# A change to a kernel

A Trainium2 kernel in raw Bass. Each change is traced through the code before it is run; then its result is given, and at the end why.

## The inputs

From the reference program:

~~~python
kernel_name = 'mk_gnn_ffn_d1_gnn_r8_3ebd99'
~~~

The reference program's inputs, by name, type and shape:

~~~text
x: float32 [6250, 256]
src: int32 [206250]
dst: int32 [206250]
edge_weight: float32 [206250]
L0_gnn_W6: float32 [256, 256]
L0_gnn_b6: float32 [256]
L0_gnn_W7: float32 [256, 256]
L0_gnn_b7: float32 [256]
L0_gnn_Wp: float32 [256, 256]
L0_gnn_bp: float32 [256]
L0_ffn_gamma: float32 [256]
L0_ffn_beta: float32 [256]
L0_ffn_Wr: float32 [256, 8]
L0_ffn_br: float32 [8]
L0_ffn_W1: float32 [8, 256, 512]
L0_ffn_b1: float32 [8, 512]
L0_ffn_W2: float32 [8, 512, 256]
L0_ffn_b2: float32 [8, 256]
~~~

## The kernel

This version passes the check below. Parts that the changes do not touch are left out, as marked.

~~~python
from contextlib import ExitStack
import concourse.bass as bass
from concourse import mybir
F32 = mybir.dt.float32
BF16 = mybir.dt.bfloat16
I32 = mybir.dt.int32
U32 = mybir.dt.uint32
ALU = mybir.AluOpType
ACT = mybir.ActivationFunctionType
AX_X = mybir.AxisListType.X
RMAX = bass.bass_isa.ReduceOp.max
P = 128
TG = 8
TS = 1
TI = 2
TQ = 2
WIN = 32
GROWS = 64
GPI = 8
RING = 4
OH_RING = 3
X_LOADS = 5
STATS_FROM = 3
PT = 2
ACT_TILES = 2
NEWTON = 3
RSQRT_MAGIC = 0x5F3759DF
CHUNKS = 24
CT = 30
DT = CHUNKS * CT
TW = 7
LOOP_GROUPS = 96
STEP_FROM = 3
GROUP_AT = [7 * s + 2 for s in range(GPI)]
COMBINE_AFTER = 3
EARLY_PAIRS, LOOP_PAIRS, TAIL_FROM = 9, 22, 4
MERGED_PAIRS = 10, 11
PAIR_SLOTS, PAIR_EVERY = 4, 3
CAP = 6400
# ... lines 40 to 46 stand in the diff
def ceil_div(a, b):
    return -(-a // b)
class Links:
    def __init__(self, eng, sem):
        self.eng, self.sem, self.base, self.n = eng, sem, 0, 0
    def at(self, base):
        self.base, self.n = base, 0
        return self
    def __call__(self, ins, wait=None):
        self.n += 1
        ins.then_inc(self.sem, 1)
        if wait:
            wait(self.eng, self.sem, self.base + self.n)
        else:
            self.eng.wait_ge(self.sem, self.base + self.n)
def gnn_moe_kernel(nc, A):
    x, src, dst, ew = A["x"], A["src"], A["dst"], A["edge_weight"]
    out = A["out"]
    N, D = A["n_nodes"], x.shape[1]
    E8 = src.shape[1]
    NG = A["n_groups"]
    NE = A["n_experts"]
    H = A["hidden"]
    KD = D // P
    HC = H // P
    NIT = E8 // (TG * GPI)
    FULL, REM = NG // GPI, NG % GPI
    NPAIR = ceil_div(N, PT * P)
    NB = NPAIR * PT
    XB_ALL = ceil_div(N, P)
    NPASS = ceil_div(N, WIN)
    GALL = E8 // TG
    NQ = E8 // TQ
    ROW = D + 1
    LAST = N - (NPAIR - 1) * PT * P
    AWID = P + TW
    KEYS = XB_ALL * TW
    MID = KEYS // 2
    G0 = DT // TG
    L1_GROUPS = NG - G0
    TAIL = L1_GROUPS - LOOP_GROUPS
    ZROWS = NB * P + P
    assert KD == 2 and D == 256 and NE == 8 and HC == 4
    assert NPAIR == FULL and NIT == FULL + 1 and 0 < LAST <= P
    assert N + P <= CAP and (2 * N + NE * (P - 1)) // P == BLOCKS
    assert DT % TG == 0 and XB_ALL == NB - 1 and TAIL > 0 and LOOP_GROUPS * 2 == CHUNKS * GPI
    XB = NB // X_LOADS
    with ExitStack() as ctx:
        def sb(name, shape, dt=F32):
            return ctx.enter_context(nc.sbuf_tensor(name, shape, dt))
        def sem(name):
            return ctx.enter_context(nc.semaphore(name))
        def sems(name, n):
            return [sem(f"{name}{i}") for i in range(n)]
        table = [nc.dram_tensor(f"table{i}", (XB_ALL * P, ROW), F32, kind="Internal").ap() for i in range(2)]
        zsum = [nc.dram_tensor(f"zsum{i}", (ZROWS, ROW), F32, kind="Internal").ap() for i in range(2)]
        rows_of = nc.dram_tensor("rows_of", (GALL * P, TG * ROW), F32, kind="Internal").ap()
        chunks = nc.dram_tensor("chunks", (CHUNKS * P, XB_ALL * AWID), F32, kind="Internal").ap()
        FILL, TRASH = NE * CAP, NE * CAP + P
        sorted_x = nc.dram_tensor("sorted_x", (TRASH + PT * P, PAY), F32, kind="Internal").ap()
        acc = nc.dram_tensor("acc", (NB * P, D), F32, kind="Internal").ap()
        w_sb = sb("w_sb", [P, E8])
        rel = sb("rel", [P, E8])
        src_i = sb("src_i", [P, E8], I32)
        s_all = sb("s_all", [P, RING * TG * WIN])
        s_mat = s_all[:, :].rearrange("p (r t w) -> p r t w", r=RING, t=TG)
        zs = sb("zs", [P, ROW])
        zc = sb("zc", [GROWS, 2, ROW])
        zcd = sb("zcd", [P, 2, ROW])
        zk = sb("zk", [P, ROW])
        ccol = sb("ccol", [P, GALL])
        csel = sb("csel", [P, GALL])
        cseld = sb("cseld", [P, CHUNKS])
        bg_i = sb("bg_i", [P, GALL], I32)
        bc_i = sb("bc_i", [P, CHUNKS], I32)
        off_i = sb("off_i", [P, DT], I32)
        w7 = sb("w7", [P, KD, D])
        cols = sb("cols", [P, 4 * KD + NE * HC])
        b6c, b7c, gac, bec = (cols[:, KD * i:KD * (i + 1)] for i in range(4))
        b1c = cols[:, 4 * KD:]
# ... lines 127 to 337 left out
        z_in = [sems(f"z_in{L}_", 2) for L in range(2)]
# ... lines 339 to 345 left out
        b2_mm, acc_ready, acc_stored, place_links, placed, mask_links = (
            sem(n) for n in ("b2_mm", "acc_ready", "acc_stored", "place_links", "placed", "mask_links"))
        sent = sem("sent")
# ... lines 349 to 369 left out
        def bc_mid(ap, n):
            return ap.unsqueeze(1).broadcast_to([P, n, ap.shape[-1]])
        def bc_in(ap, n):
            return ap.unsqueeze(2).broadcast_to([P, ap.shape[-1], n])
        def tiles(ap, it, s):
            return ap[:, bass.ds(it * (GPI * TG) + s * TG, TG)]
        def pair_rows(t, b):
            return t[bass.ds(b * (PT * P), PT * P), :].rearrange("(t p) n -> p t n", p=P)
        PAIRS_FROM = STATS_FROM + X_LOADS
        ONES = 2 * (FULL - PAIRS_FROM) - NPAIR
        NORM_SLOT, XT_SLOT, PRODUCT_SLOT, FEAT_SLOT = (0, 3), (3, 6), (2, 5), (5, 7)
        assert 0 <= ONES
        def degree_iterations(eng, f, between=None):
            with eng.Fori(0, STATS_FROM) as it:
                f(it, None, [])
            with eng.Fori(STATS_FROM, PAIRS_FROM) as it:
                f(it, it - STATS_FROM, [])
            if between:
                between()
            with eng.Fori(PAIRS_FROM, PAIRS_FROM + ONES) as it:
                f(it, None, [it - PAIRS_FROM])
            def twos(it):
                first = it * 2 - (2 * PAIRS_FROM + ONES)
                f(it, None, [first, first + 1])
            with eng.Fori(PAIRS_FROM + ONES, FULL - 1) as it:
                twos(it)
            twos(FULL - 1)
        def wait_apart(eng, sem_, value):
            if not isinstance(value, int):
                eng.compute_val(value)
            eng.wait_ge(iota_made, 3)
            eng.wait_ge(sem_, value)
        def flag(eng):
            eng.wait_ge(setup_done, SETUP_DONE)
            return eng.value_load(bad_i[0:1, 0:1], min_val=0, max_val=1)
        def chunk_slot(it, u):
            return 2 * it - 1 + u // CT, u % CT - STEP_FROM
        STEPS = CT - 4
        ZERO_BEHIND = (8, 16, 23, STEPS - 1)
        SLICES = len(ZERO_BEHIND)
        def first_of_step(step):
            return XB_ALL * step // STEPS
        def slice_bounds(i):
            return first_of_step(ZERO_BEHIND[i - 1] + 1) if i else 0, first_of_step(ZERO_BEHIND[i] + 1)
        LATE_PAIR = LOOP_PAIRS + 1
        TURNS = TAIL - TAIL_FROM
        TAIL_PAIRS = [range(0)] * TAIL_FROM + [range(LATE_PAIR * k // TURNS, LATE_PAIR * (k + 1) // TURNS)
                                               for k in range(TURNS)]
        LAST_STEPS = [STEPS * k // TAIL_FROM for k in range(TAIL_FROM + 1)] + [STEPS] * TURNS
        def all_passes(eng, L, f, before, between, after):
            with eng.Fori(0, NPASS) as w:
                before(w)
                with eng.Fori(0, GALL) as g:
                    f[0](g, w * GALL + g + L * NPASS * GALL)
                between(w)
                with eng.Fori(0, GALL) as g:
                    f[1](g, w * GALL + g + L * NPASS * GALL)
                after(w)
        def tiles_of(ap, g):
            return ap[:, bass.ds(g * TG, TG)]
        DENSE_PAIRS, GROUP_PAIRS = range(MERGED_PAIRS[0]), range(MERGED_PAIRS[-1] + 1, NPAIR)
        def tiles_before(row):
            return ceil_div(row * NG * TG, N)
        def chunks_for(b):
            return ceil_div(tiles_before((b + 1) * PT * P) + CT // 2, CT)
        def groups_for(b):
            return min(ceil_div(tiles_before((b + 1) * PT * P) + 2 * TG - DT, TG), L1_GROUPS)
        SLOT_STEPS = [STEPS * j // 4 for j in range(5)]
        def pair_from(b):
            if b in DENSE_PAIRS:
                return 4 * chunks_for(b) + 1
            return 4 * CHUNKS + 2 if b in MERGED_PAIRS else groups_for(b)
        def pair_starts():
            slot, starts = 0, []
            for b in sorted(range(NPAIR), key=lambda b: (pair_from(b), b)):
                slot = max(slot, pair_from(b))
                starts.append((slot, b))
                slot += PAIR_EVERY
            return starts
        STARTS = pair_starts()
# ... lines 450 to 455 stand in the diff
                f(n, c if c < CHUNKS else None, j, n if n < L1_GROUPS else None, STAGES_AT[n])
        def blocks_of(b):
            return 1 if isinstance(b, int) and b == NPAIR - 1 else PT
        @block.sync
        def _(sp):
            sp.dma_start(src_i[:, :], src).then_inc(src_in, 16)
            sp.dma_start(w_sb[:, :], ew).then_inc(w_in, 16)
            for i in range(X_LOADS):
                rows = x[i * XB * P:(i + 1) * XB * P, :].rearrange("(t p) n -> p t n", p=P)
                sp.wait_ge(dve_setup, 1)
                sp.dma_start(x_all[:, i * XB:(i + 1) * XB], rows).then_inc(x_in, 16)
            for t, a in ((w6, A["W6"]), (w7[:], A["W7"])):
                sp.dma_start(t, a.rearrange("(k p) n -> p k n", p=P)).then_inc(consts_in, 16)
            for t, a in ((b6c, A["b6"]), (b7c, A["b7"]), (gac, A["gamma"]), (bec, A["beta"]), (b1c, A["b1"])):
                sp.dma_start(t, a).then_inc(consts_in, 16)
            zero_rows = zrow[:, 0, 0, :]
            def zero_fill(L, first):
                sp.dma_start(zsum[L][first, :], zero_rows).then_inc(z_stored[L], 16)
            sp.wait_ge(zero_made, 1)
            for L in range(2):
                for i in range(TAIL_FILLS):
                    zero_fill(L, slice(ZROWS - (i + 1) * P, ZROWS - i * P))
            end, bulk = E8 - 1, P - 16
            again = ([(dst_l, dst)],
                     [(prev_l[1:bulk + 1, :], dst[0:bulk, :]), (prev_l[bulk + 1:P, :], dst[bulk:P - 1, :]),
                      (prev_l[0:1, 1:], dst[P - 1:P, 0:end])],
                     [(next_l[0:bulk, :], dst[1:bulk + 1, :]), (next_l[bulk:P - 1, :], dst[bulk + 1:P, :]),
                      (next_l[P - 1:P, 0:end], dst[0:1, 1:]), (next_l[P - 1:P, end:], dst[P - 1:P, end:])],
                     [(ewn_l[0:bulk, :], ew[1:bulk + 1, :]), (ewn_l[bulk:P - 1, :], ew[bulk + 1:P, :]),
                      (ewn_l[P - 1:P, 0:end], ew[0:1, 1:]), (ewn_l[P - 1:P, end:], ew[P - 1:P, end:])],
                     [(tmin_l, dst[0:1, :].broadcast_to([P, E8]))],
                     [(tmax_l, dst[P - 1:P, :].broadcast_to([P, E8]))])
            for i, loads in enumerate(again):
                sp.wait_ge(f_norm, ceil_div((i + 1) * E8, PT * D))
                for t, a in loads:
                    sp.dma_start(t, a).then_inc(late_in, 16)
            for i in range(TABLE0_PARTS):
                first, last = i * XB, min((i + 1) * XB, XB_ALL)
                sp.wait_ge(xp_scaled, i + 1)
                sp.dma_start(table[0][first * P:last * P, :].rearrange("(h p) n -> p h n", p=P),
                             xp[:, first:last]).then_inc(table_in[0], 16)
            def store_group(L, n):
                m = L * L1_GROUPS + n
                base = sp.value_load(bg_i[0:1, G0 + n:G0 + n + 1], min_val=0, max_val=ZROWS - GROWS)
                sp.wait_ge(zc_ready, m + 1)
                sp.wait_ge(z_stored[L], n * 16 + 16 * ZERO_FILLS[L])
                sp.dma_start(zsum[L][bass.ds(base, GROWS), :], zc[:, m % 2]).then_inc(z_stored[L], 16)
            def chunk_base(c):
                return sp.value_load(bc_i[0:1, c:c + 1], min_val=0, max_val=ZROWS - 2 * P)
            def store_rows(L, c):
                base = chunk_base(c)
                sp.wait_ge(zcd_ready[L], c + 1)
                if c:
                    sp.wait_ge(zd_stored[L], 16 * c)
                sp.dma_start(zsum[L][bass.ds(base, P), :], zcd[:, c % 2]).then_inc(zd_stored[L], 16)
            def store_chunk(c):
                sp.wait_ge(added, CT * (c + 1))
                sp.dma_start(chunks[c * P:(c + 1) * P, :], adj[:, c % 2].rearrange("p h w -> p (h w)")
                             ).then_inc(chunk_stored, 16)
            def load_chunk(c):
                sp.wait_ge(applied[1], SLICES * (c - 1))
                sp.dma_start(adj[:, c % 2].rearrange("p h w -> p (h w)"), chunks[c * P:(c + 1) * P, :]
                             ).then_inc(chunk_in[c % 2], 16)
            def load_pair(L, b, slot, turn, made):
                if made is not None:
                    sp.wait_ge(zr_made[L], made)
                sp.dma_start(zrow[:, slot], pair_rows(zsum[L], b)).then_inc(z_in[L][slot], 16)
            def load_early(b):
                if b == EARLY_PAIRS:
                    sp.wait_ge(zd_stored[0], 16 * CHUNKS)
                if b >= LOOP_PAIRS:
                    sp.wait_ge(z_stored[0], 16 * (ZERO_FILLS[0] + groups_for(b)))
                load_pair(0, b, b % 2, b // 2, b - 1 if b > 1 else None)
            def store_table(b):
                sp.wait_ge(p_out, b + 1)
                if isinstance(b, int) and b == NPAIR - 1:
                    sp.dma_start(table[1][b * PT * P:, :], xp[:, XB_ALL - 1]).then_inc(p_stored, 16)
                else:
                    sp.dma_start(pair_rows(table[1], b), xp[:, bass.ds(b * PT, PT)]).then_inc(p_stored, 16)
            def load_l2_consts():
# ... lines 536 to 602 left out
                    if g is not None:
                        store_group(1, g)
                    if n == 4 * CHUNKS - 1:
                        merge_rows(1)
                        store_rows(1, CHUNKS - 1)
                    for i, b, s in stages:
                        if s == PAIR_SLOTS - 1:
                            store_acc(i, b)
                layer2_slots(layer2_slot)
            with sp.Else():
                for L in range(2):
                    if L == 0:
                        sp.wait_ge(table_in[0], 16 * TABLE0_PARTS)
                    else:
                        sp.wait_ge(p_stored, 16 * NPAIR)
                    sp.wait_ge(z_stored[L], 16 * TAIL_FILLS)
                    sp.dma_start(table[L][:, D:ROW].rearrange("(b p) a -> p (b a)", p=P), do_col[:, 0:XB_ALL],
                                 allow_slow_non_contiguous=True).then_inc(do_in_table, 16)
                    with sp.Fori(0, GALL) as g:
                        wait_apart(sp, rows_stored, (g + L * GALL) * 16)
                        sp.dma_start(idx, tiles_of(src, g)).then_inc(idx_in, 16)
                        wait_apart(sp, e_gathered, (g + L * GALL) * (16 * TG) + 16 * TG)
                        sp.dma_start(rows_of[bass.ds(g * P, P), :], gat[:, 0].rearrange("p t n -> p (t n)")
                                     ).then_inc(rows_stored, 16)
                    sp.wait_ge(rows_stored, 16 * GALL * (L + 1))
                    with sp.Fori(0, NPASS) as w:
                        with sp.Fori(0, GALL) as g:
                            wait_apart(sp, e_mm, w * GALL + g + L * NPASS * GALL)
                            sp.dma_start(gat[:, 0].rearrange("p t n -> p (t n)"), rows_of[bass.ds(g * P, P), :]
                                         ).then_inc(e_in, 16)
                        sp.wait_ge(pass_out, w + L * NPASS + 1)
                        sp.dma_start(zsum[L][bass.ds(w * WIN, WIN), :], zk[0:WIN, :]).then_inc(pass_stored, 16)
                    sp.wait_ge(pass_stored, 16 * NPASS * (L + 1))
                    if L == 0:
                        with sp.Fori(0, NPAIR - 1) as b:
                            load_pair(0, b, 0, b, b)
                            store_table(b)
                        load_pair(0, NPAIR - 1, 0, NPAIR - 1, NPAIR - 1)
                        store_table(NPAIR - 1)
                load_l2_consts()
                with sp.Fori(0, NPAIR) as b:
                    load_pair(1, b, 0, b, b)
                    load_x(b, b)
                    store_acc(b, b)
            sp.wait_ge(sent, 16 * 2 * PT * NPAIR)
            sp.wait_ge(pay0_made, 1)
            sp.dma_start(sorted_x[FILL:FILL + P, :], pay0[:, :]).then_inc(filled, 16)
            sp.wait_ge(counted, 1)
            for e in range(NE):
                end = sp.value_load(fill_i[0:1, e:e + 1], min_val=0, max_val=FILL)
                sp.dma_start(sorted_x[bass.ds(end, P), :], pay0[:, :]).then_inc(filled, 16)
            sp.wait_ge(filled, 16 * (1 + NE))
            for j in range(BLOCKS):
                first = sp.value_load(first_i[0:1, j:j + 1], min_val=0, max_val=FILL)
                if j >= XB_RING:
                    sp.wait_ge(xe_T, j - XB_RING + 1)
                    sp.wait_ge(cols_made, j - XB_RING + 1)
                sp.dma_start(xe[:, j % XB_RING], sorted_x[bass.ds(first, P), :]).then_inc(xe_in[j % XB_RING], 16)
            sp.wait_ge(y_added, 16 * BLOCKS)
            whole = N // PARTS_OUT * PARTS_OUT
            sp.dma_start(out[0:whole, :].rearrange("(a r) n -> a (r n)", a=PARTS_OUT),
                         acc[0:whole, :].rearrange("(a r) n -> a (r n)", a=PARTS_OUT)).then_inc(out_stored, 16)
            sp.dma_start(out[whole:N, :], acc[whole:N, :]).then_inc(out_stored, 16)
            sp.wait_ge(out_stored, 32)
        @block.gpsimd
        def _(pool):
            pool.iota(iota_i, pattern=[[1, P]], base=0, channel_multiplier=0).then_inc(iota_made, 1)
            pool.iota(row_i, pattern=[[0, 1]], base=0, channel_multiplier=1).then_inc(iota_made, 1)
            pool.iota(tok_i[:, :], pattern=[[P, NB]], base=0, channel_multiplier=1).then_inc(iota_made, 1)
            pool.iota(key_i, pattern=[[1, KEYS]], base=-MID, channel_multiplier=0).then_inc(iota_made, 1)
            pool.wait_ge(bad_made, 1)
            pool.partition_all_reduce(bad_all[:, :], bad_f[:, 7:8], P, RMAX).then_inc(bad_shared, 1)
            def gathers(L, n):
                m = L * L1_GROUPS + n
                r = m % RING
                if m >= RING:
                    pool.wait_ge(seg_done, m - RING + 1)
                for j in range(TG):
                    col = (G0 + n) * TG + j
                    pool.indirect_dma_start(gat[:, r, j, :], None, table[L],
# ... lines 683 to 690 stand in the diff
            with pool.If(bad < 1):
                pool.wait_ge(src_in, 16)
                pool.wait_ge(table_in[0], 16 * TABLE0_PARTS)
                for n in range(L1_GROUPS):
                    gathers(0, n)
                pool.wait_ge(p_stored, 16 * NPAIR)
# ... lines 697 to 704 stand in the diff
                    pool.wait_ge(src_in, 16)
                    def one(g):
                        wait_apart(pool, idx_in, (g + L * GALL) * 16 + 16)
                        for j in range(TG):
                            pool.indirect_dma_start(gat[:, 0, j, :], None, table[L],
                                                    bass.IndirectOffsetOnAxis(ap=idx[:, j:j + 1], axis=0)
                                                    ).then_inc(e_gathered, 16)
                    with pool.Fori(0, GALL) as g:
                        one(g)
                with pool.Fori(0, NPAIR) as b:
                    for q in range(2 * PT):
                        send(b, 0, q)
            pool.wait_ge(acc_stored, 16 * NPAIR)
            for j in range(BLOCKS):
                pool.wait_ge(y_ready, j + 1)
                if j:
                    pool.wait_ge(y_added, 16 * j)
                pool.indirect_dma_start(acc, bass.IndirectOffsetOnAxis(ap=row_e[:, j % XB_RING], axis=0),
                                        ye[:, j % 2], None, compute_op=ALU.add).then_inc(y_added, 16)
        @block.vector
        def _(dve):
            step = Links(dve, dve_setup)
            dve.memset(zrow[:, 0, 0, :], 0.0).then_inc(zero_made, 1)
            dve.memset(zc[:], 0.0)
            dve.memset(zcd[:], 0.0)
            dve.memset(eps[:, :], 1e-12)
            dve.memset(zero[:, :], 0.0)
            dve.memset(pay0[:, :], 0.0)
            dve.memset(ones_b[:, :], 1.0)
            dve.memset(bad_f[:, :], 0.0)
            dve.wait_ge(iota_made, 4)
            dve.tensor_copy(iota_f[:, :], iota_i)
            dve.tensor_copy(iota_b[:, :], iota_i)
            dve.tensor_copy(iota_key[:, 0:KEYS], key_i)
            step(dve.tensor_copy(row_f[:, :], row_i))
            dve.tensor_copy(tok[:, :], tok_i[:, :])
            dve.tensor_scalar(next_of[:, :], iota_f[:, 0:NE], float(CAP), None, ALU.mult)
            dve.tensor_scalar(first_of[:, :], iota_f[:, 0:NE], float(CAP), None, ALU.mult)
            dve.tensor_scalar(tri[:, :], iota_f[:, :], row_f[:, 0:1], None, ALU.is_gt)
            dve.tensor_scalar(pay0[:, PAY - 1:PAY], row_f[:, :], float(N), None, ALU.add).then_inc(pay0_made, 1)
            step(dve.tensor_scalar(ident[:, :], iota_f[:, :], row_f[:, 0:1], None, ALU.is_equal))
            dve.tensor_copy(iota_rep, bc_in(iota_f[:, :], TI))
            dve.wait_ge(src_in, 16)
            step(dve.tensor_single_scalar(src_hi_i, src_i[:, :], 7, op=ALU.logical_shift_right))
            step(dve.tensor_single_scalar(src_lo_i, src_i[:, :], P - 1, op=ALU.bitwise_and))
            step(dve.tensor_copy(src_hi, src_hi_i))
            dve.tensor_copy(src_lo, src_lo_i).then_inc(src_made, 1)
            dve.tensor_copy(src_lo_f, src_lo_i).then_inc(src_made, 1)
            for i in range(2):
                dve.wait_ge(part_made, i + 1)
                dve.tensor_tensor(rest[i], w_sb[:, :] if i == 0 else rest[0], w3[:, i, :],
                                  ALU.subtract).then_inc(rest_made, 1)
                dve.wait_ge(rest_made, i + 1)
            dve.wait_ge(part_made, 3)
            dve.wait_ge(src_made, 2)
            dve.memset(xp[:, :, D:ROW], 1.0)
            def rsqrt_of(link, var):
                v, y, a, b = (rv[:, i, 0:var.shape[-1]] for i in range(4))
                half = rvi[:, 0:var.shape[-1]]
                link(dve.tensor_scalar(v, var, 1e-5, None, ALU.add))
                link(dve.tensor_single_scalar(half, v.bitcast(I32), 1, op=ALU.logical_shift_right))
                link(dve.tensor_scalar(y.bitcast(I32), half, -1.0, float(RSQRT_MAGIC), ALU.mult, ALU.add))
                for _ in range(NEWTON):
                    link(dve.tensor_tensor(a, y, y, ALU.mult))
                    link(dve.tensor_tensor(b, a, v, ALU.mult))
                    link(dve.tensor_scalar(a, b, -0.5, 1.5, ALU.mult, ALU.add))
                    link(dve.tensor_tensor(y, a, y, ALU.mult))
                return y
            NORM_STEPS = 2 + 3 + 4 * NEWTON
            def norm_of(link, given):
                for t in range(PT):
                    last = dve.bn_stats(st6[:, t, :], given[:, t, :])
                link(last, wait_apart)
                for t in range(PT):
                    last = dve.bn_aggr(mv[:, t, :], st6[:, t, :])
                link(last)
                return rsqrt_of(link, mv[:, 0:PT, 1])
            def normalize(to, given, y):
                for t in range(PT):
                    last = dve.tensor_scalar(to[:, t, :], given[:, t, :], mv[:, t, 0:1], y[:, t:t + 1], ALU.subtract,
# ... lines 785 to 823 left out
            def degree_iteration(it, load, pairs):
                for s in range(GPI):
# ... lines 826 to 828 left out
                    for i, b in enumerate(pairs):
# ... lines 830 to 936 left out
            def tile_offsets(t):
                _, values = nc.values_load_multi_w_load_instructions(
# ... lines 939 to 964 left out
            def scale_pair(L, b, i, slot, turn, free, roots):
                dve.wait_ge(z_in[L][slot], turn * 16 + 16)
                here = rs_in[:, bass.ds(b * PT, PT)]
                if roots:
                    dve.tensor_scalar(din2[:, 0, :], zrow[:, slot, :, D], 2.0 ** -20, None, ALU.max).then_inc(din_made, 1)
# ... lines 970 to 974 left out
                for t in range(PT):
                    last = dve.tensor_scalar(zr[:, slot, t], zrow[:, slot, t, 0:D], rs_in[:, bass.ds(b * PT + t, 1)],
# ... lines 977 to 980 left out
            def residual_and_norms(i, slot, sent_pairs):
                ln.at(i * LN_STEPS)
                dve.wait_ge(proj_mm, i + 1)
                if not isinstance(i, int) or i:
# ... lines 985 to 992 left out
                if sent_pairs is not None:
                    wait_apart(dve, sent, sent_pairs * (16 * 2 * PT))
                normalize(zx[:, slot, :, 0:D], xs, y).then_inc(z_ready, 1)
# ... lines 996 to 999 left out
            def router(i, b, slot):
# ... lines 1001 to 1013 left out
                if isinstance(b, int) and b == NPAIR - 1:
# ... lines 1015 to 1021 left out
                dve.tensor_copy(zx[:, slot, :, PAY - 1], tok[:, bass.ds(b * PT, PT)])
                route(dve.tensor_tensor(zx[:, slot, :, D:D + NE], wsel[:, :, 0, :], wsel[:, :, 1, :], ALU.add))
# ... lines 1024 to 1036 left out
            def places(i, b, slot):
# ... lines 1038 to 1043 left out
                if isinstance(b, int) and b == NPAIR - 1:
                    place(dve.tensor_tensor(idx_f, idx_f, trash.unsqueeze(2).broadcast_to([P, PT, 2]), ALU.add))
                dve.tensor_copy(idx_i[:, slot], idx_f).then_inc(placed, 1)
# ... lines 1047 to 1049 left out
            def pair_stage(i, b, s, slot, turn, sent_pairs):
                if s == 0:
                    scale_pair(1, b, i, slot, turn, i, False)
                if s == 1:
                    residual_and_norms(i, slot, sent_pairs)
                if s == 2:
                    router(i, b, slot)
                if s == 3:
                    places(i, b, slot)
# ... lines 1059 to 1105 left out
            def experts():
# ... lines 1107 to 1109 left out
                for j in range(BLOCKS):
                    if j % LOADED == 0:
                        _, of = nc.values_load_multi_w_load_instructions(
# ... lines 1113 to 1214 left out
        def _(act):
# ... lines 1216 to 1308 left out
            def layer2_slot(n, c, j, g, stages):
# ... lines 1310 to 1315 left out
                for i, _, s in stages:
# ... lines 1317 to 1319 left out
                for i, _, s in stages:
# ... lines 1321 to 1366 left out
            def degree_iteration(it, load, pairs):
                for s in range(GPI):
                    act_one_hots(it, s)
                    for i, b in enumerate(pairs):
# ... lines 1371 to 1447 left out
        def _(pe):
# ... lines 1449 to 1510 left out
            def pair_T(L, b, slot):
                pe.wait_ge(zr_made[L], b + 1)
                pe.wait_ge(h_ready[L], b)
                for t in range(PT):
                    for k in range(KD):
                        last = pe.transpose(ps_T[:, k, t * P:(t + 1) * P], zr[:, slot, t, k * P:(k + 1) * P],
# ... lines 1517 to 1533 left out
            def normed_T(i, slot):
                pe.wait_ge(z_ready, i + 1)
                for t in range(PT):
                    for k in range(KD):
                        last = pe.transpose(ps_zT[:, k, t * P:(t + 1) * P], zx[:, slot, t, k * P:(k + 1) * P],
                                            ident[:, :])
                last.then_inc(zT_mm, 1)
            def logits(i):
                pe.wait_ge(zT_ready, i + 1)
                pe.wait_ge(wT_ready, i)
                pe.wait_ge(placed, i)
# ... lines 1545 to 1549 left out
            def ranks(i, slot):
# ... lines 1551 to 1557 left out
                for t in range(PT):
                    last = pe.transpose(ps_wT[:, t], zx[:, slot, t, D:D + NE], ident[:, :])
# ... lines 1560 to 1566 left out
            def stage_first(i, slot, s):
                if s == 0:
                    pair_T(1, i, slot)
                if s == 2:
                    normed_T(i, slot)
                if s == 3:
                    ranks(i, slot)
# ... lines 1574 to 1580 left out
            def layer2_slot(n, c, j, g, stages):
# ... lines 1582 to 1588 left out
                for i, _, s in stages[:1]:
# ... lines 1590 to 1594 left out
                for i, _, s in stages[:1]:
                    stage_last(i, s)
                for i, _, s in stages[1:]:
# ... lines 1598 to 1629 left out
            def degree_iteration(it, load, pairs):
                for s in range(GPI):
                    out_degrees(it, s)
                    for i, b in enumerate(pairs):
# ... lines 1634 to 1715 left out
def kernel(**inputs):
# ... lines 1717 to 1722 left out
    ne, _, h = a["L0_ffn_W1"].shape
# ... lines 1724 to 1751 left out
    aps.update(n_nodes=n, n_groups=n_groups, n_experts=ne, hidden=h)
# ... lines 1753 to 1755 left out
~~~

## The check

Each version is built for the chip and then run in the instruction-level simulator with its race detector on. The run must end, and the outputs must be finite and agree with the reference within bounds. A version can fail by a data race, a semaphore race, a deadlock, NaN or inf, wrong values, a read of memory that it has not written, or a refusal by the build. The simulator fills memory that was never written with NaN and refuses most reads of bytes that still belong to an earlier tile.

## Change 1, to the kernel above

~~~diff
--- before.py
+++ after.py
@@ -40,7 +40,7 @@
 PAY = 265
 XB_RING = 3
 BLOCKS = 105
-SEND_LAG = 7
+SEND_LAG = 5
 PARTS_OUT = 16
 TINY_EW = 2.0 ** -15
 HUGE_EW = 2.0 ** 40
@@ -450,6 +450,8 @@
         SLOTS = STARTS[-1][0] + PAIR_SLOTS
         STAGES_AT = [[(i, b, n - slot) for i, (slot, b) in enumerate(STARTS) if 0 <= n - slot < PAIR_SLOTS]
                      for n in range(SLOTS)]
+        SENDS_AT = [[(i, n - slot - SEND_LAG) for i, (slot, b) in enumerate(STARTS) if n - slot - SEND_LAG in (0, 1)]
+                    for n in range(SLOTS + SEND_LAG)]
         def layer2_slots(f):
             for n in range(SLOTS):
                 c, j = n // 4, n % 4
@@ -683,8 +685,9 @@
                                             bass.IndirectOffsetOnAxis(ap=src_i[:, col:col + 1], axis=0)
                                             ).then_inc(gathered[r], 16)
             def send(i, slot, q):
-                wait_apart(pool, placed, i + 1)
-                wait_apart(pool, sent, (i * (2 * PT) + q) * 16)
+                if q == 0:
+                    wait_apart(pool, placed, i + 1)
+                    wait_apart(pool, sent, i * (2 * PT * 16))
                 pool.indirect_dma_start(sorted_x, bass.IndirectOffsetOnAxis(
                     ap=idx_i[:, slot, q // 2, q % 2:q % 2 + 1], axis=0), zx[:, slot, q // 2, :], None).then_inc(sent, 16)
             bad = flag(pool)
@@ -697,8 +700,9 @@
                 for n in range(SLOTS + SEND_LAG):
                     if n < L1_GROUPS:
                         gathers(1, n)
-                    for i, _, q in STAGES_AT[n - SEND_LAG] if n >= SEND_LAG else []:
-                        send(i, i % 2, q)
+                    for i, half in SENDS_AT[n]:
+                        for q in range(half * PT, half * PT + PT):
+                            send(i, i % 2, q)
             with pool.Else():
                 for L in range(2):
                     pool.wait_ge(do_in_table, 16 * (L + 1))
~~~

### Trace

1. The diff, hunk by hunk.
 - `SEND_LAG` goes from 7 to 5. It sets how many slots after a pair's start gpsimd sends it.
 - New list `SENDS_AT` holds (pair, half) per slot, for `n - slot - SEND_LAG in (0, 1)`.
 - `send` now waits on `placed` and `sent` only for `q == 0`. The old wait `sent >= (i * (2 * PT) + q) * 16` stood before every send. Touched: `sorted_x` (DRAM), `idx_i`, `zx`, `sent`, `placed`.
 - The gpsimd layer-2 loop issues two sends per slot over two slots, where it issued one per slot over four.

2. Are all sends still issued, once and in order? With PT = 2, half 0 gives q = 0, 1 at slot+5, and half 1 gives q = 2, 3 at slot+6. `slot += PAIR_EVERY` puts the next pair at least 3 slots later, so its half 0 comes at slot+8 or later. The last pair starts at SLOTS - 4 because `SLOTS = STARTS[-1][0] + PAIR_SLOTS`. Its sends fall at n = SLOTS+1 and SLOTS+2, below SLOTS+5. Indices `q // 2` and `q % 2` cover both tiles and both choices. The list is complete and in ascending i.

3. Can the shorter lag deadlock? `placed` for pair i comes from DVE at stage 3, slot+3. gpsimd waits for it at n = slot+5, after issuing `gathers(1, slot+5)`, so the gathers DVE and PE need up to slot+3 are already queued. In the other direction, DVE at stage 1 of pair i+2 (slot+7 or later) waits for `sent_pairs * 64`. Reuse of `zx[:, i % 2]` needs pair i sent, and those sends now sit at gpsimd's n = slot+6, behind a gather that waits `seg_done >= m - 3`, that is, groups at or before slot+2. With lag 7 the last send of pair i stood at slot+10, so the new position is earlier on the same queue. No cycle appears in the printed lines; the exact `sent_pairs` argument is left out.

4. Does `sent` stay unambiguous? Pair 0's q = 0 waits for 0, pair 1's for 64, pair 2's for 128. Four DMAs of a pair are in flight on one semaphore, and 64(i+1) is reached only when all four have given their full 16. Pair i+1 cannot add before that, as its q = 0 waits for exactly that total. DVE's `sent_pairs * (16 * 2 * PT)` and sync's `16 * 2 * PT * NPAIR` are multiples of 64. No wait remains on an intermediate value, so partial completions cannot satisfy one early.

5. Are `idx_i` and `zx` valid for q = 1..3 without their own `placed` wait? gpsimd issues in order, so the q = 0 wait `placed >= i + 1` precedes them. `dve.tensor_copy(idx_i[:, slot], idx_f).then_inc(placed, 1)` writes both tiles and both choices at once. `zx` is read by DMA and was filled at earlier stages. That suspicion closes.

6. What orders the four writes into `sorted_x`? Formerly q = 1 waited for `(4i+1)*16`, q = 2 for `(4i+2)*16`, q = 3 for `(4i+3)*16`, so each scatter landed before the next was issued. Now nothing stands between q = 0 and q = 1, nor between q = 2 and q = 3, nor across the halves except gathers, whose `seg_done` waits say nothing about `sent`. All four are gpsimd DMAs; the Trainium skill's page on DMA (DMA: Bandwidth & Descriptors) states that two DMAs through the same engine and queue are not ordered in their writes, and nothing orders DMAs across the 16 engines. A wait on the completion semaphore does.

7. Do the rows of two scatters overlap? For ordinary tokens a row goes to two different experts' regions at ranked positions, spaced by `CAP`, so real rows should be disjoint. The exception is the last pair. `LAST = N - (NPAIR - 1) * PT * P` with `0 < LAST <= P`, so its tile 1 holds 128 rows that are no token at all, and tile 0 holds 128 - LAST more. `places` then runs `idx_f + trash.unsqueeze(2).broadcast_to([P, PT, 2])`: one trash value per (partition, tile), given equally to both choices.

8. Could the two choices still differ on those rows? `sorted_x` has `TRASH + PT * P` rows, so the trash area is 256 rows, exactly one per (partition, tile); 512 would be needed for a separate row per choice. The masking behind `idx_f` for a non-token is in left-out lines, but the broadcast and the area size fit only a base of zero for both choices. So q = 2 and q = 3 of pair NPAIR-1 both name the same 128 trash rows, and q = 0 and q = 1 share 128 - LAST of them.

9. By hand on the last pair: i = NPAIR-1; q = 0 waits `sent >= 64(NPAIR-1)`; q = 1 is issued straight after. One slot later, with no gathers if n >= L1_GROUPS, q = 2 and q = 3 are issued with no wait. Two outstanding writes cover the same DRAM bytes. If the detector takes an indirect write as covering all of `sorted_x`, the clash appears already at pair 0, q = 0 against q = 1. The fallback branch has the same `send`.

10. Would values suffer? Both choices write the same `zx[:, slot, q // 2, :]` row, and trash rows lie beyond `FILL + P`, which no expert block appears to read. Numbers would agree; the fault is the missing order.

11. Weighing: coverage, deadlock, semaphore totals and source reads hold. The unordered scatters into one tensor, with shared trash rows in the last pair at the least, are present on every schedule. A data race on `sorted_x` is expected first. The remaining doubt is whether the detector treats same-queue gpsimd scatters as ordered, or ignores their rows.

Verdict before the run: it fails with a data race (chance of passing: 14 in 100).

### Result

The version failed with a data race.

~~~text
RaceCondition: Single-core race (core 0)
WRITE(sorted_x) without proper synchronization with prior op WRITE(sorted_x) that updates sent to 1552, but this WRITE only waited on sent >= 1536. Both are SDMA packets (numbered per (queue, engine) ring, over the whole run, in the order their producers registered them): prior is packet #1888 on SWDGE queue 0 (qPoolDynamic) engine 10; current is packet #1889 on SWDGE queue 0 (qPoolDynamic) engine 10: same ring (engine 10), but no packet from #1888 up to (not including) #1889 carries DMB or WB, and a bit on the later packet itself orders nothing before it. Remedy: DMB or WB on the earlier pack [cut]
Prior Instruction I-12914 :  PL DMACopy out=[dt.float32@sorted_x_set:[[265, 51584], [1, 265]]] in=[dt.float32@arena_set+8224:[[39315, 128], [1, 265]], dt.int32@arena_set+39219:[[39315, 128], [1, 1]], R[Pool_last_index_12912]] queue=qPoolDynamic mode=Copy oob_is_err=True cce_op=AluOpType.bypass single_packet=False ant_dge_precooked=False  update:S[sent]+=16
Current Instruction I-12917 :  PL DMACopy out=[dt.float32@sorted_x_set:[[265, 51584], [1, 265]]] in=[dt.float32@arena_set+8224:[[39315, 128], [1, 265]], dt.int32@arena_set+39220:[[39315, 128], [1, 1]], R[Pool_last_index_12915]] queue=qPoolDynamic mode=Copy oob_is_err=True cce_op=AluOpType.bypass single_packet=False ant_dge_precooked=False  update:S[sent]+=16
~~~

## Trying a fix

Step 9 found it: prior WRITE(sorted_x) raises sent to 1552 = (24 * 4 + 1) * 16, so it is q = 0 of i = 24, the last pair; the current write, q = 1, waited only for 1536. The fallback's dynamic i shares the fault.

~~~diff
--- before.py
+++ after.py
@@ -689,4 +689,6 @@
                     wait_apart(pool, placed, i + 1)
                     wait_apart(pool, sent, i * (2 * PT * 16))
+                elif not isinstance(i, int) or i == NPAIR - 1:
+                    wait_apart(pool, sent, (i * (2 * PT) + q) * 16)
                 pool.indirect_dma_start(sorted_x, bass.IndirectOffsetOnAxis(
                     ap=idx_i[:, slot, q // 2, q % 2:q % 2 + 1], axis=0), zx[:, slot, q // 2, :], None).then_inc(sent, 16)
~~~

Each later scatter of the last pair now waits for the full count of the one before, so shared trash rows are ordered; the fallback does so for every pair. Pairs 0 to 23 keep four sends behind one wait, and the message names only pair 24. The new waits need only sends already issued, so no deadlock or count changes. A fault after that point, hidden until now, is the remaining risk, and it looks small. Chance of passing: 91 in 100.

The patched version passed the check.

The run confirms that the detector accepts the last pair's scatters with a `sent` wait before each; it was not run on a chip. The patch cures the fault for the check, at the price of the last pair's overlap. The wait between the tiles (before q = 2) is likely more order than needed, as are the fallback's for earlier pairs. No run tests the fallback guard alone. That the rows are shared trash rows rests on left-out lines.

## Why change 1 failed

The rule is in the message and on the Trainium skill's page DMA: Bandwidth & Descriptors: two DMAs on one ring are not ordered in their writes, and the completion semaphore orders them. Before the change, `wait_apart(pool, sent, (i * (2 * PT) + q) * 16)` stood before each send and gave that order.

On a chip the result should be the same (not run): both writes take the same source row, and expert loads start at most at `FILL` and span P rows, ending where `TRASH` begins.

On a chip. Only the checker objects to this; by the code and the pages no harm to the result on a chip follows (not run).

The trace in hindsight. Steps 6 to 9 decided it, and they hold. Step 8 rested partly on left-out masking lines, and said so. The results settle two doubts: the detector does not take same-queue scatters as ordered, and it did not treat each scatter as covering all of `sorted_x`, since pairs 0 to 23 passed without a wait between their sends. Step 10's view that numbers would agree was not tested. The fallback branch, also named in step 9, is guarded again in the patched version.

To carry over. When a completion wait between indirect scatters is dropped, check whether any indices, padding and trash indices included, make two of them write the same rows; the last partial block is one place to look.
